# A change to a kernel

A Trainium2 kernel in raw Bass. Each change is traced through the code before it is run; then its result is given, and at the end why.

## The kernel

This version passes the check below. Parts that the changes do not touch are left out, as marked.

~~~python
import numpy as np
import concourse.bass as bass
from concourse import mybir
from contextlib import ExitStack
F32 = mybir.dt.float32
I32 = mybir.dt.int32
U32 = mybir.dt.uint32
ALU = mybir.AluOpType
ACT = mybir.ActivationFunctionType
AX = mybir.AxisListType
B, N, D = 4, 1024, 128
H = 16
HD = D // H
C = 32
P = 128
NOUT = (N + 2) // 3
L2 = -(-NOUT // C)
L1 = (N - C * L2) // C
T1 = C * L1
SKIP = (N - NOUT) - T1
NT = L1 + L2
ROWS = 3 * L2
# ... lines 23 to 25 left out
COLS = P * HD
HALF = COLS // 2
assert T1 + C * L2 == N and SKIP >= 0
U = 2
class Tokens:
    def __init__(self, name, rows, valid):
        self.name, self.rows = name, rows
        self.n = len(rows)
        self.need = (valid - E) // P + E
        self.tiles = -(-self.need // U) * U
        self.groups = [(4 * g, min(4 * g + 4, self.n)) for g in range(-(-self.n // 4))]
class Run:
    def __init__(self, t, first, n, g0, base):
        self.t, self.first, self.n, self.g0, self.base = t, first, n, g0, base
OTHERS = Tokens("others", [j for j in range(ROWS) if j % 3], 2 * B * (N // 3))
MIXED = Tokens("mixed", [j for j in range(ROWS) if j % 3 == 0], B * NOUT)
# ... lines 42 to 47 stand in the diff
    parts["ident"] = np.eye(P)
    parts["block"] = (p[:, None] // HD == p[None, :] // HD)
    parts["minus"] = -1.0 * parts["block"]
    parts["heads"] = (p[:, None] // HD == np.arange(H)[None, :])
    parts["diag8"] = (p[:, None] % HD == np.arange(HD)[None, :])
    parts["pair"] = np.concatenate([np.zeros((P, H)), parts["heads"], np.zeros((P, H))], 1)
    parts["before"] = (p[:, None] < p[None, :])
    parts["ones"] = np.ones((P, P))
    parts["mean"] = np.full((P, P), 1.0 / D)
    valid = row_valid()
    for t in (OTHERS, MIXED):
        v = valid[:, t.rows]
        parts["valid_" + t.name] = v
# ... lines 61 to 66 stand in the diff
    at, n = {}, 0
    for k, a in parts.items():
        at[k] = (n, n + a.shape[1])
        n += a.shape[1]
    return np.concatenate([np.asarray(a, np.float32) for a in parts.values()], 1), at
# ... lines 72 to 81 left out
NEED = [next(i for i in range(NT) if tile_of(i) == hi - 1) for lo, hi in GROUPS]
EARLY = 3
NORMED = {i: EARLY + i for i in range(NG - EARLY)}
def uses(i):
    found = []
    for n in range(EARLY, NG):
        ahead = NEED[n] - i
# ... lines 89 to 96 left out
    for n in range(2, NG):
        ahead = NEED[n] - i
# ... lines 99 to 122 left out
def ports():
# ... lines 124 to 129 left out
    first = list(count)
    for k, (kind, n) in enumerate(u for i in range(NT) for u in uses(i)):
        put(kind, n, 6 + k % 2)
    return at, first, count
PORT, PORT_FIRST, PORT_ALL = ports()
def spread(ap, *shape):
    return ap.to_broadcast([P, *shape])
def build(nc, a, out, xs, ys, scr):
    ctx = ExitStack()
    with ctx:
        def sb(name, shape, dt=F32):
            return ctx.enter_context(nc.sbuf_tensor(name, shape, dt))
        def sem(name):
# ... lines 143 to 148 stand in the diff
        eps = sb("eps", [P, 1])
        early = sb("early", [P, L2 * COLS])
        late0 = 7776
        x_at = [k * D for k in range(L1)] + [6144 + k * D for k in range(L2)]
        xr = [early[:, k:k + D] for k in x_at]
        xr1 = early[:, 0:L1 * D].rearrange("p (s d) -> p s d", s=L1)
        xr2 = early[:, 6144:6144 + L2 * D].rearrange("p (s d) -> p s d", s=L2)
# ... lines 156 to 169 left out
        assert ch_end == late0 and 6144 + L2 * D <= late0 and 4096 + L2 * D <= 6144
        qs = early[:, :].rearrange("p (s h x v) -> p s h x v", s=L2, h=2, v=4)
        xf = sb("xf", [P, ROWS, D])
# ... lines 173 to 201 left out
        s_cst, s_cst2, s_xf, s_wa = sem("s_const"), sem("s_const_rest"), sem("s_xf"), sem("s_attn_weights")
        s_x = [sem(f"s_x_part{k}") for k in range(3)]
        s_wl = sem("s_wout_lnw")
        s_zero, s_xfz = sem("s_zeros"), sem("s_xf_zeroed")
        s_st, s_mv, s_sd, s_rs, s_xn = sem("s_stats"), sem("s_mv"), sem("s_std"), sem("s_rstd"), sem("s_xn")
        s_lns, s_xna, s_xst, s_rows, s_rowz = (sem("s_ln_shift"), sem("s_xn_act"), sem("s_xn_stored"), sem("s_rows_in"),
                                               sem("s_rows_zeroed"))
        s_filled = [sem(f"s_filled{b}") for b in range(8)]
        s_taken = [sem(f"s_taken{b}") for b in range(8)]
        s_wge = sem("s_wge")
        s_sq, s_nm, s_rk, s_rke = sem("s_ksq"), sem("s_normmax"), sem("s_rk"), sem("s_rk_spread")
        s_gk, s_y, s_yk, s_p = sem("s_gk"), sem("s_y"), sem("s_yk"), sem("s_p")
        two = lambda n: [sem(f"{n}{h}") for h in (0, 1)]
# ... lines 215 to 217 left out
        s_bc = sem("s_bcopy")
        s_min, s_bin = sem("s_matrices_in"), sem("s_sums_in")
        s_mout, s_bout, s_sout = sem("s_m_out"), sem("s_b_out"), sem("s_s_out")
        s_cm, s_cb, s_ca = sem("s_chain_mul"), sem("s_chain_sums"), sem("s_chain_state")
        s_chout = sem("s_chain_out")
        s_vd, s_q = two("s_vd"), two("s_q")
        s_o, s_og, s_mu, s_od, s_osq, s_dw = (sem("s_o"), sem("s_og"), sem("s_mu"), sem("s_od"), sem("s_osq"),
                                              sem("s_dw"))
        s_var, s_sd2, s_rs2, s_at, s_x1 = sem("s_var"), sem("s_std2"), sem("s_rstd2"), sem("s_at"), sem("s_x1")
# ... lines 227 to 235 left out
        def take(n, dt=F32):
            k = next(k for k, r in enumerate(rooms) if r.shape[1] >= n)
            piece, rooms[k] = rooms[k][:, 0:n], rooms[k][:, n:]
            return piece if dt == F32 else piece.bitcast(dt)
        fb = {}
        assert ch_end + OTHERS.n * D + HALF <= L2 * COLS
        late = [early[:, ch_end + j * D:ch_end + (j + 1) * D] for j in range(OTHERS.n)]
        for t in (MIXED, OTHERS):
            q = {}
            fb[t.name] = q
            if t is OTHERS:
                q["back"] = take(t.n * D)
                rooms = [early[:, nm:2 * nm], early[:, 2 * nm + nb:2 * nm + 2 * nb]]
                q["rows"] = late
                q["shared"] = late
                held = (decayed.rearrange("p a b -> p (a b)"), vterm.rearrange("p a b -> p (a b)"),
                        state[:].rearrange("p a b -> p (a b)"))
# ... lines 253 to 262 stand in the diff
                q[name] = take(t.n * E)
            for name in ("r_nt", "r_ti", "r_ts", "r_one"):
                q[name] = take(E)
            q["r_tf"] = take(t.tiles)
            q["score"] = sb("score_" + t.name, [P, t.n])[:]
            for name in ("mx", "mw", "slot"):
                q[name] = take(t.n)
            q["idx"] = sb("slots_" + t.name, [P, t.n], I32)
            if t is MIXED:
                q["stats"] = stats[:, 0:t.n]
                q["mv"] = sb("mv_" + t.name, [P, t.n, 2])
                q["rstd"] = sb("rstd_" + t.name, [P, t.n])
            q["te"] = sb("te_" + t.name, [1, t.tiles // U * 4], I32)
        def xT_route(t, g):
            lo, hi = t.groups[g]
            return wnat_all[:, 0:(hi - lo) * P] if t is OTHERS else work_all[:, lo * P:hi * P]
        def xT_shared(t, g):
            lo, hi = t.groups[g]
            return work_all[:, 0:(hi - lo) * P] if t is OTHERS else work_all[:, lo * P:hi * P]
        at = {OTHERS.name: 4 * P, MIXED.name: MIXED.n * P}
        f_silu = {t.name: work_all[:, at[t.name]:at[t.name] + 4 * P] for t in (OTHERS, MIXED)}
# ... lines 284 to 292 stand in the diff
        xnT = [e_h[:].rearrange("p u f -> p (u f)"), e_hT[:].rearrange("p u f -> p (u f)")]
        yk_at = e_y[:].rearrange("p b u d -> p (b u d)")
        b_x, b_h = bank[6][:, 0:U * P], bank[7]
        def b_gu(run, b):
            return (bank[0], bank[1]) if b and run is not RUNS[1] else (bank[4], bank[5])
        def b_y(run):
            return bank[6][:, U * P:] if run is RUNS[1] else bank[2][:, 0:U * P]
        b_gate, b_up, b_tok = (bank[0], bank[2]), (bank[1], bank[3]), bank[7]
        def b_xT(t, g):
            return bank[6] if t is OTHERS else (bank[6], bank[3], bank[0])[g]
        b_rank = {OTHERS.name: (bank[4], bank[5]), MIXED.name: (bank[4], bank[5])}
        s_wf = sem("s_ffn_weights")
        s_we = sem("s_expert_weights")
        s_xz = sem("s_slots_zeroed")
        s_fst, s_fmv, s_fsd, s_frs, s_fn = (sem("s_f_stats"), sem("s_f_mv"), sem("s_f_std"), sem("s_f_rstd"),
                                            sem("s_f_normed"))
        s_lt, s_lx, s_lg, s_flc = sem("s_r_transposed"), sem("s_r_xT"), sem("s_logits"), sem("s_logits_out")
        s_ft, s_fx, s_fgu = sem("s_f_transposed"), sem("s_f_xT"), sem("s_f_gate_up")
        s_fsg, s_fh, s_fy, s_fa = sem("s_f_silu"), sem("s_f_h"), sem("s_f_y"), sem("s_f_added")
        s_link = sem("s_route_link")
        s_oh, s_rank, s_mx, s_score = sem("s_onehot"), sem("s_rank"), sem("s_max"), sem("s_score")
        s_idx, s_te, s_sc, s_scat = sem("s_slots"), sem("s_tile_experts"), sem("s_scaled"), {t: sem("s_scattered_" + t) for t in fb}
        s_ei, s_et, s_ex, s_eg, s_es = (two("s_e_in"), sem("s_e_transposed"), sem("s_e_xT"), sem("s_e_gate_up"),
# ... lines 316 to 327 stand in the diff
                Run(OTHERS, BESIDE, both - BESIDE, BESIDE, ((BESIDE + 1) // 2, BESIDE // 2)),
                Run(MIXED, 0, MIXED.tiles // U, both, ((BESIDE + 1) // 2 + both - BESIDE, BESIDE // 2))]
        block = ctx.enter_context(nc.Block())
# ... lines 331 to 336 left out
        NOG = len(OTHERS.groups)
# ... lines 338 to 351 left out
        def rows_of(ap, t, lo, hi):
            if t is MIXED:
                return ap[:, 3 * lo:3 * hi - 2:3, :]
            return ap[:, 3 * lo // 2:3 * hi // 2, :].rearrange("p (r q) d -> p r q d", q=3)[:, :, 1:3, :]
        def tiles_of(ap, t):
            if t is MIXED:
                return ap.rearrange("p (r d) -> p r d", d=D)
# ... lines 359 to 366 stand in the diff
            for k in range(looped, n):
                pair(0, k, n - 1 - k)
        REGION = ((0, L1), (L1, L2))
        def per_col(tile, k, n, h, w):
            x = slice(h * P // 2, (h + 1) * P // 2) if w == HD else slice(0, P)
            ap = steps[:, slice(tile, tile + 1) if type(tile) is int else bass.ds(tile, 1), k:k + n, x].rearrange("p t e x -> p (t e) x")
            return ap.unsqueeze(3).to_broadcast([P, n, P * 4 // w, w])
# ... lines 374 to 383 stand in the diff
                if type(i) is not int or i + k >= 2:
                    engine.wait_ge(s_et, i + (k + run.g0 - 1))
                elif run.g0:
                    engine.wait_ge(s_et, run.g0)
                engine.dma_start(e_in[:, k % 2], x_in[:, bass.ds(i * U + (k + run.first) * U, U), :]
                             ).then_inc(s_ei[k % 2], 16)
            def pair(i, k, ahead):
                if ahead > 2:
                    load(i, k + 3)
                engine.wait_ge(s_eo, i + (k + run.g0 + 2))
                engine.dma_start(y_out[:, bass.ds(i * U + (k + run.first) * U, U), :], e_y[:, k % 2]
                             ).then_inc(s_ew[k % 2], 16)
            for k in range(3):
                load(0, k)
            over_pairs(engine, run, pair)
        @block.sync
        def _(sp):
# ... lines 401 to 405 left out
            for b in range(B):
                sp.dma_start(xr1[b * C:(b + 1) * C, split:, :], x_tokens(b, split, L1)).then_inc(s_x[0], 16)
            for b in range(B):
                sp.dma_start(xr1[b * C:(b + 1) * C, 0:split, :], x_tokens(b, 0, split)).then_inc(s_x[1], 16)
            for b in range(B):
                sp.dma_start(xr2[b * C:(b + 1) * C, :, :], x_tokens(b, L1, NT)).then_inc(s_x[2], 16)
            sp.dma_start(cst[:, HEAD:], a["const"][:, HEAD:]).then_inc(s_cst2, 16)
# ... lines 413 to 419 left out
            sp.dma_start(lnw[:], a["ln_w"].rearrange("(h v o) -> v h o", v=HD, o=1),
                         allow_slow_non_contiguous=True).then_inc(s_wl, 16)
            sp.wait_ge(s_xfz, 1)
            n = 3 * SKIP
            last = N - ((C - 1) * ROWS - n)
            for b in range(B):
                g0 = b * C
                sp.dma_start(xf[g0:g0 + 1, n:, :], a["x"][b:b + 1, 0:ROWS - n, :]).then_inc(s_xf, 16)
# ... lines 428 to 430 left out
                sp.dma_start(xf[g0 + C - 1:g0 + C, 0:last, :], a["x"][b:b + 1, N - last:, :]).then_inc(s_xf, 16)
# ... lines 432 to 444 left out
            sp.wait_ge(s_xst, 16 * B * NG)
# ... lines 446 to 449 left out
            assert n % 3 == 0 and (last - 1) % 3 == 0
            for b in range(B):
                g0 = b * C
                xn = normed
                middle = xn[b, ROWS - n:(C - 1) * ROWS - n, :].rearrange("(g r) d -> g r d", r=ROWS)
                sp.dma_start(xa[g0:g0 + 1, n // 3:, :], xn[b:b + 1, 0:ROWS - n:3, :]).then_inc(s_rows, 16)
                sp.dma_start(xa[g0 + 1:g0 + C - 1, :, :], middle[:, 0::3, :]).then_inc(s_rows, 16)
                sp.dma_start(xa[g0 + C - 1:g0 + C, 0:(last + 2) // 3, :], xn[b:b + 1, N - last:N:3, :]).then_inc(s_rows, 16)
                sp.dma_start(late3[g0:g0 + 1, n // 3:, :, :], pairs_of(xn[b:b + 1, 0:ROWS - n, :])).then_inc(s_rows, 16)
                sp.dma_start(late3[g0 + 1:g0 + C - 1, :, :, :], pairs_of(middle)).then_inc(s_rows, 16)
# ... lines 460 to 469 stand in the diff
                        sp.wait_ge(s_state[h], L1 + 1)
                        sp.wait_ge(s_bp[h], L1 + 1)
                    sp.dma_start(gu.rearrange("p (e f) -> p e f", e=E), a["gate_up_proj"].rearrange("e p f -> p e f")
# ... lines 473 to 477 left out
                for h in (0, 1):
                    sp.wait_ge(s_state[h], sum(n + 1 for _, n in REGION[:r + 1]))
                sp.dma_start(scr["m"][r].rearrange("(b p) x -> p b x", p=P),
                             state[:].rearrange("p a (b x) -> p (a b) x", b=B // 2)).then_inc(s_mout, 16)
# ... lines 482 to 486 left out
                for vh in (0, 1):
                    sp.dma_start(ch_m[r][vh * B * H:(vh + 1) * B * H].rearrange("l j c i -> l (j c i)"),
# ... lines 489 to 491 left out
                sp.dma_start(scr["b"][r].rearrange("(b p) x -> p b x", p=P),
                             sums if r else b_out.rearrange("p (b x) -> p b x", b=B)).then_inc(s_bout, 16)
                sp.wait_ge(s_bout, 16 * (r + 1))
                for vh in (0, 1):
                    sp.dma_start(ch_b[r][vh * B * H:(vh + 1) * B * H].rearrange("l v c i -> l (v c i)"),
                                 scr["b"][r].rearrange("(l v) x -> l (v x)", v=HD)[:, vh * COLS:(vh + 1) * COLS]
                                 ).then_inc(s_bin, 16)
            for k in (0, 1):
                sp.sem_inc(s_ew[k], 16)
            sp.wait_ge(s_scat[OTHERS.name], 16 * OTHERS.n)
            pairs_in_out(sp, RUNS[0])
            run = RUNS[1]
            x_in, y_out = routed(run.t)
            def load_one(i):
                sp.wait_ge(s_et, i + run.g0)
                sp.dma_start(e_in[:, 0], x_in[:, bass.ds((i + run.first) * U, U), :]).then_inc(s_ei[0], 16)
            def store_one(i):
                sp.wait_ge(s_eo, i + (run.g0 + 2))
                sp.dma_start(y_out[:, bass.ds((i + run.first) * U, U), :], e_y[:, 0]).then_inc(s_ew[0], 16)
            load_one(0)
            load_one(1)
            with sp.Fori(2, run.n) as i:
                load_one(i)
                store_one(i - 2)
# ... lines 516 to 540 stand in the diff
            for dst, src in ((wqkv[:, 1], "Wk"), (wlow[:, 0], "Wf1"), (wlow[:, 1], "Wo1"), (wup[:, 0], "Wf2"),
                             (wup[:, 1], "Wo2"), (wgs[:], "Wg"), (wqkv[:, 2], "Wv"), (wqkv[:, 0], "Wq")):
                act.dma_start(dst, a[src]).then_inc(s_wa, 16)
            def route_xT(t, g):
                lo, hi = t.groups[g]
                act.wait_ge(s_lt, g + 1)
                S.activation(xT_route(t, g), b_xT(t, g)[:, 0:(hi - lo) * P], ACT.Copy).then_inc(s_lx, 1)
            def logits_out(t):
                act.wait_ge(s_lg, 1)
                S.activation(fb[t.name]["lg"], b_tok[:, 0:t.n * E], ACT.Copy).then_inc(s_flc, 1)
            def score(t):
                act.wait_ge(s_mx, 1 + (t is MIXED))
                S.activation(fb[t.name]["score"], fb[t.name]["mx"], ACT.Sigmoid).then_inc(s_score, 1)
            def row_std(t):
                q = fb[t.name]
                act.wait_ge(s_fmv, t.n)
                S.activation(q["rstd"][:], q["mv"][:, :, 1], ACT.Sqrt, bias=eps[:]).then_inc(s_fsd, 1)
            def std(lo, hi):
                act.wait_ge(s_mv, hi)
                S.activation(rstd[:, lo:hi], mv[:, lo:hi, 1], ACT.Sqrt, bias=eps[:]).then_inc(s_sd, 1)
# ... lines 561 to 567 left out
            def evict(kind, n, dst, func=ACT.Copy, cols=HALF, rows=P):
# ... lines 569 to 571 left out
                S.activation(dst, src, func).then_inc(s_taken[b], 1)
            def evict_slot(kind, n, k, func):
# ... lines 574 to 576 left out
                S.activation(slot(lo, hi, k), tiles3(bank[b], n), func).then_inc(s_taken[b], 1)
            def k_square(n):
                lo, hi = GROUPS[n]
                act.wait_ge(*taken("K", n))
                S.activation(slot(lo, hi, PP), slot(lo, hi, K), ACT.Square).then_inc(s_sq, 1)
# ... lines 582 to 584 left out
            def spread_rk(n):
# ... lines 586 to 590 left out
                S.activation(rks[:, 0:wide_of(n)].rearrange("p (s i) -> p s i", i=HD),
                             rk[:, lo * H:hi * H].unsqueeze(2).to_broadcast([P, (hi - lo) * H, HD]),
                             ACT.Copy).then_inc(s_rke, 1)
            def front(i):
                for kind, n in uses(i):
# ... lines 596 to 629 left out
                    if kind == "totals":
                        b, k = PORT[kind, n]
                        act.wait_ge(s_filled[b], k + 1)
                        S.activation(fb[OTHERS.name]["r_tot"].rearrange("p (e n) -> p e n", e=E),
                                     bank[b][:, 0:OTHERS.n * E].rearrange("p (n e) -> p e n", e=E),
                                     ACT.Copy).then_inc(s_taken[b], 1)
# ... lines 636 to 665 left out
            def shared(t):
                for g, (lo, hi) in enumerate(t.groups):
                    n, w = GA[t.name] + g, (hi - lo) * P
                    if t is OTHERS:
                        act.wait_ge(s_ft, n + 1)
                        S.activation(xT_shared(t, g), b_xT(t, g)[:, 0:w], ACT.Copy).then_inc(s_fx, 1)
                    for k in (0, 1):
# ... lines 673 to 675 left out
                        S.activation(f_silu[t.name][:, 0:w], b_gate[k][:, 0:w], ACT.Silu).then_inc(s_fsg, 1)
            act.sem_inc(s_uc[0], 1)
            act.sem_inc(s_uc[1], 1)
            def copy_sums(dst):
                for h in (0, 1):
                    act.wait_ge(s_ba[h], 1 + (NT if dst is ucopy else L1))
                    if dst is ucopy:
                        act.wait_ge(s_bp[h], NT + 1)
                S.activation(dst, ps[2][:], ACT.Copy).then_inc(s_bc, 1)
            for i in range(NT):
# ... lines 686 to 690 left out
                for h in (1, 0):
                    act.wait_ge(s_uterm[h], i + 1)
                    act.wait_ge(s_bp[h], i + 1)
                    S.activation(ucopy[:, h], bank[2 * h + 1], ACT.Copy).then_inc(s_uc[h], 1)
# ... lines 695 to 697 left out
            def copy_x(run, i, k, b):
                act.wait_ge(s_et, i + (k + run.g0 + 1))
                S.activation(e_xT[:, b], b_x.rearrange("p (u d) -> p u d", u=U), ACT.Copy).then_inc(s_ex, 1)
            def silu(run, i, k, u, b):
                act.wait_ge(s_eg, i * U + ((k + run.g0) * U + u + 1))
                if type(i) is not int or i + k + run.g0:
                    act.wait_ge(s_eh, i * U + ((k + run.g0 - 1) * U + u + 1))
                S.activation(e_sg[:, u], b_gu(run, b)[u][:, 0:F], ACT.Silu).then_inc(s_es, 1)
            def copy_h(run, i, k):
                act.wait_ge(s_eht, i + (k + run.g0 + 1))
# ... lines 708 to 714 stand in the diff
                    if ahead:
                        silu(run, i, k + 1, 0, (k + 1) % 2)
                    copy_h(run, i, k)
                    if ahead:
                        silu(run, i, k + 1, 1, (k + 1) % 2)
                    if ahead > 1:
                        copy_x(run, i, k + 2, k % 2)
                    copy_y(run, i, k, k % 2, i * 8 + 16 * (k // 2 + 1 + run.base[k % 2]))
                copy_x(run, 0, 0, 0)
                copy_x(run, 0, 1, 1)
                for u in range(U):
                    silu(run, 0, 0, u, 0)
                over_pairs(act, run, pair)
            act.sem_inc(s_eo, 1)
            shared(OTHERS)
            pairs(RUNS[0])
            turn = act.alloc_register("turn_act")
            run = RUNS[1]
# ... lines 733 to 760 left out
            with act.Fori(2, run.n + 1) as i:
                step(i, True, True)
            step(run.n + 1, False, True)
            if run.n + 2 < L2:
                act.reg_mov(turn, L1 + run.n + 1)
                with act.Fori(run.n + 2, L2 - 1) as i:
                    step(i, False, False)
                step(L2 - 1, False, False, more=False)
            S.activation(rstd2[:, 0:1], eps[:], ACT.Sqrt)
            for g, (lo, hi) in enumerate(QGROUPS):
                act.wait_ge(s_od, g + 1)
                S.activation(osq[:, lo * P:hi * P], od[:, lo * P:hi * P], ACT.Square).then_inc(s_osq, 1)
            act.wait_ge(s_var, 1)
            S.activation(rstd2[:], bank[3][:, 0:L2], ACT.Sqrt, bias=eps[:]).then_inc(s_sd2, 1)
            row_std(MIXED)
            for g in range(len(MIXED.groups)):
                route_xT(MIXED, g)
            logits_out(MIXED)
# ... lines 779 to 795 stand in the diff
        @block.gpsimd
        def _(pool):
            G.memset(zeros[:], 0.0).then_inc(s_zero, 1)
            G.memset(eps[:], LN_EPS).then_inc(s_zero, 1)
            G.memset(xf[:], 0.0).then_inc(s_xfz, 1)
            pool.wait_ge(s_wa, 128)
            G.tensor_copy(wge[:].rearrange("p (h i) -> p h i", i=HD),
                          wgs[:].unsqueeze(2).to_broadcast([P, H, HD])).then_inc(s_wge, 1)
# ... lines 804 to 813 stand in the diff
                for j in range(t.n):
                    scatter_tile(t, j)
            def gather(t, pairs):
                q = fb[t.name]
                for k in (0, 1):
                    pool.wait_ge(s_ew[k], 16 * (pairs[k] + 1))
# ... lines 820 to 826 stand in the diff
                pool.wait_ge(*taken("G", n))
                G.tensor_tensor(slot(lo, hi, PP), slot(lo, hi, Y), slot(lo, hi, K), ALU.mult).then_inc(s_gk, 1)
            def y_of(n):
# ... lines 830 to 832 left out
                G.tensor_tensor(slot(lo, hi, Y), slot(lo, hi, PP), slot(lo, hi, FF), ALU.mult).then_inc(s_y, 1)
            def y_keys(n):
# ... lines 835 to 839 left out
                G.tensor_tensor(tiles3(yk_at, n), slot(lo, hi, Y), slot(lo, hi, K), ALU.mult).then_inc(s_yk, 1)
            def p_of(n):
                lo, hi = GROUPS[n]
                pool.wait_ge(*taken("c", n))
                G.tensor_tensor(slot(lo, hi, PP), slot(lo, hi, PP), slot(lo, hi, Y), ALU.subtract).then_inc(s_p, 1)
# ... lines 845 to 858 left out
            def add_u_term(h, step):
                pool.wait_ge(s_uterm[h], step + 1)
                G.tensor_tensor(decayed[:, h], decayed[:, h], work[:, h, 1], ALU.add).then_inc(s_add[h], 1)
            for i in range(1, NT + 1):
                coming = NEED.index(i + 2) if i + 2 in NEED[2:] else None
                add_u_term(1, i - 1)
                if coming is not None:
# ... lines 866 to 869 left out
                if coming is not None:
                    y_of(coming)
                for h in (1, 0):
                    v_times_u(h, i - 1)
                if coming is not None:
                    y_keys(coming)
            first = NT + 2
            pool.wait_ge(s_xz, 64)
            pool.wait_ge(s_idx, 1)
            for m in range(1, 2 * C):
                r, i = (m - 1) // C, (m - 1) % C
                pool.wait_ge(s_bin, 32 * (r + 1))
                if m > 2:
                    pool.wait_ge(s_ca, m - 2 + (m - 3) // C + 1)
                G.tensor_copy(ch_pr[:, m % 2, :, :, HD], ch_b[r][:, :, i, :]).then_inc(s_cb, 1)
# ... lines 885 to 888 left out
            G.dma_start(scr["s"].rearrange("(l i) x -> l i x", i=HD),
                        ch_s[:, :, 0:C, :].rearrange("l i c v -> l i (c v)")).then_inc(s_sout, 16)
            pool.wait_ge(s_sout, 16)
            pool.wait_ge(s_scat[OTHERS.name], 16 * OTHERS.n)
            G.dma_start(state[:].rearrange("p v (b x) -> p (v b) x", b=B),
                        scr["s"].rearrange("(g q) x -> q g x", q=P)).then_inc(s_chout, 16)
            turn = pool.alloc_register("turn_pool")
            pool.wait_ge(s_scat[OTHERS.name], 16 * OTHERS.n)
# ... lines 897 to 899 left out
            with pool.Fori(0, L2) as i:
                tile = i + L1
                for h in (0, 1):
                    pool.wait_ge(s_state[h], i + (first + 1))
# ... lines 904 to 907 left out
                for h in (0, 1):
                    pool.wait_ge(s_state[h], i + (first + 2))
                    G.tensor_tensor(qs[:, bass.ds(i, 1), h].rearrange("p s x v -> p (s x) v"),
                                    state[:, h].rearrange("p (x v) -> p x v", v=4),
                                    qT[:, bass.ds(G.snap(i * P), P)].unsqueeze(2).to_broadcast([P, P, 4]),
                                    ALU.mult).then_inc(s_q[h], 1)
# ... lines 914 to 922 stand in the diff
            def settle():
                dve.wait_ge(s_link, chained[0])
            def later(ins):
# ... lines 926 to 930 left out
            def row_stats(t):
                q = fb[t.name]
                dve.wait_ge(s_x1, L2)
                for j, row in enumerate(t.rows):
                    V.bn_stats(q["stats"][:, j], xf[:, row]).then_inc(s_fst, 1)
# ... lines 936 to 938 left out
            def row_norm(t):
                q = fb[t.name]
# ... lines 941 to 944 left out
                    V.tensor_scalar(q["rows"][j], xf[:, row], q["mv"][:, j, 0:1], q["rstd"][:, j:j + 1], ALU.subtract,
                                    ALU.mult).then_inc(s_fn, 1)
            def route_part(part):
# ... lines 948 to 956 left out
                if part == 0:
                    dve.wait_ge(s_cst2, 16)
# ... lines 959 to 1012 left out
                if part == 9:
# ... lines 1014 to 1016 left out
                    V.tensor_tensor(q["idx"][:], q["slot"], c["spare_" + t.name], ALU.add).then_inc(s_idx, 1)
            def te_of(q):
                return q["r_te"][0:1].rearrange("p (m e) -> p m e", e=E)
            def route(t):
# ... lines 1021 to 1036 left out
                V.tensor_tensor(oh, oh, c["valid_" + t.name].unsqueeze(2).to_broadcast(full), ALU.mult).then_inc(s_oh, 1)
# ... lines 1038 to 1060 left out
                V.tensor_tensor(q["idx"][:], q["slot"], c["spare_" + t.name], ALU.add).then_inc(s_idx, 1)
# ... lines 1062 to 1075 left out
            def shared_add(t, g):
                lo, hi = t.groups[g]
                dve.wait_ge(s_fy, GA[t.name] + g + 1)
                V.tensor_tensor(rows_of(xf, t, lo, hi), rows_of(xf, t, lo, hi), tiles_of(b_tok[:, 0:(hi - lo) * D], t),
                                ALU.add).then_inc(s_fa, 1)
            def gate(run, i, k, b):
                if type(i) is not int or i + k + run.g0:
                    dve.wait_ge(s_eht, i + (k + run.g0))
                for u in range(U):
                    dve.wait_ge(s_es, i * U + ((k + run.g0) * U + u + 1))
# ... lines 1086 to 1138 left out
            dve.wait_ge(s_x[0], 16 * B)
# ... lines 1140 to 1144 left out
            dve.wait_ge(s_x[1], 16 * B)
            dve.wait_ge(s_x[2], 16 * B)
# ... lines 1147 to 1167 left out
            def update(h, tile, done, w, used=None):
# ... lines 1169 to 1173 left out
                V.tensor_tensor(decayed[:, h], ps[h][:, 1], decayed[:, h], ALU.add).then_inc(s_add[h], 1)
# ... lines 1175 to 1177 left out
                V.tensor_tensor(state[:, h], ps[h][:, 0], decayed[:, h], ALU.add).then_inc(s_state[h], 1)
            def begin(h):
                V.tensor_copy(bank[2 * h].rearrange("p (x w) -> p x w", w=HD),
                              c["diag8"].unsqueeze(1).to_broadcast([P, P // 2, HD])).then_inc(s_state[h], 1)
# ... lines 1182 to 1191 left out
            def next_state(h, i, dst):
                dve.wait_ge(s_term[h], i + 1)
                dve.wait_ge(s_add[h], i + 1)
                V.tensor_tensor(dst, bank[2 * h], decayed[:, h], ALU.add).then_inc(s_state[h], 1)
# ... lines 1196 to 1228 left out
            dve.wait_ge(s_rows, 16 * 6 * B)
            dve.wait_ge(s_xf, 16 * 3 * B)
# ... lines 1231 to 1234 left out
            for j in range(OTHERS.n):
                if j == 4 * HALF // D:
                    dve.wait_ge(s_mout, 32)
                V.tensor_scalar(q["scaled"][j], q["shared"][j], q["score"][:, j:j + 1], None, ALU.mult
                                ).then_inc(s_sc, 1)
# ... lines 1240 to 1252 left out
            for r, n in ((0, C), (1, C - 1)):
# ... lines 1254 to 1258 left out
                for i in range(n):
                    m = r * C + i + 1
                    dve.wait_ge(s_ca, m + r)
                    V.tensor_tensor(ch_pr[:, m % 2, :, :, 0:HD], ch_m[r][:, :, i, :].rearrange("p j i -> p i j").unsqueeze(1)
                                    .to_broadcast([P, 4, HD, HD]), ch_s[:, :, i, :].rearrange("p j v -> p v j")
                                    .unsqueeze(2).to_broadcast([P, 4, HD, HD]), ALU.mult).then_inc(s_cm, 1)
                    dve.wait_ge(s_cm, m)
                    dve.wait_ge(s_cb, m)
                    V.tensor_reduce(ch_s[:, :, i + 1, :].rearrange("p i v -> p v i"), ch_pr[:, m % 2], AX.X,
                                    ALU.add).then_inc(s_ca, 1)
# ... lines 1269 to 1302 left out
            for g, (lo, hi) in enumerate(QGROUPS):
# ... lines 1304 to 1308 left out
            for g, (lo, hi) in enumerate(QGROUPS):
                dve.wait_ge(s_at, g + 1)
                for s in range(lo, hi):
                    V.scalar_tensor_tensor(xf[:, 3 * s], psum(4 + g, lo, hi)[:, s - lo], rstd2[:, s:s + 1], xf[:, 3 * s],
                                           ALU.mult, ALU.add).then_inc(s_x1, 1)
            row_stats(MIXED)
            row_norm(MIXED)
            route(MIXED)
            shared_add(MIXED, 0)
            for g in range(1, len(MIXED.groups)):
# ... lines 1319 to 1325 stand in the diff
            def pair(i, k, ahead):
# ... lines 1327 to 1336 stand in the diff
                b, k = PORT[kind, n]
                if k:
                    pe.wait_ge(s_taken[b], k)
                return bank[b]
# ... lines 1341 to 1352 left out
            def project(kind, n):
                w = {"K": wqkv[:, 1], "V": wqkv[:, 2], "Q": wqkv[:, 0], "F": wfo[:, 0], "G": wge[:]}[kind]
                if kind == "G" and n == 0:
# ... lines 1356 to 1387 left out
            def xa_transposes(g):
                lo, hi = QGROUPS[g]
                pe.wait_ge(s_rows, 16 * 6 * B)
# ... lines 1391 to 1399 left out
            def row_transposes(g):
                lo, hi = OTHERS.groups[g]
                pe.wait_ge(s_rows, 16 * 6 * B)
# ... lines 1403 to 1416 left out
            def row_ranks(kind):
                pe.wait_ge(s_cst2, 16)
# ... lines 1419 to 1460 left out
            def rank(t):
# ... lines 1462 to 1465 left out
                T.matmul(totals[:, 0:t.n * E], c["ones"], fb[t.name]["oh"], start=True, stop=True).then_inc(s_rank, 1)
# ... lines 1467 to 1496 left out
            def shared(t):
# ... lines 1498 to 1504 left out
                for g, (lo, hi) in enumerate(t.groups):
# ... lines 1506 to 1516 left out
                    if n:
                        pe.wait_ge(s_fa, n)
# ... lines 1519 to 1555 left out
            def x_transposes(run, i, k, b, loaded):
                pe.wait_ge(s_ei[b], loaded)
                for u in range(U):
                    ins = T.transpose(b_x[:, u * P:(u + 1) * P], e_in[:, b, u], c["ident"])
                ins.then_inc(s_et, 1)
# ... lines 1561 to 1565 left out
            def h_transposes(run, i, k):
                for u in range(U):
                    pe.wait_ge(s_eh, i * U + ((k + run.g0) * U + u + 1))
# ... lines 1569 to 1572 left out
            def down(run, i, k, of):
                ex = [pe.snap(r, min_val=0, max_val=E - 1) for r in of]
                pe.wait_ge(s_eo, i + (k + run.g0 + 1))
# ... lines 1576 to 1581 left out
            def pairs(run):
                def loaded(i, k):
                    return i * 8 + 16 * (k // 2 + 1 + run.base[k % 2])
                def pair(i, k, ahead):
                    if ahead:
                        next_experts(run, i, k + 1)
                        gate_up(run, i, k + 1, (k + 1) % 2, 0)
                    h_transposes(run, i, k)
                    if ahead:
                        gate_up(run, i, k + 1, (k + 1) % 2, 1)
                    if ahead > 1:
                        x_transposes(run, i, k + 2, k % 2, loaded(i, k + 2))
                    down(run, i, k, now if ahead else then)
                pe.wait_ge(s_te, 1 + (run.t is MIXED))
                next_experts(run, 0, 0)
                pe.wait_ge(s_eo, run.g0 + 1)
                x_transposes(run, 0, 0, 0, loaded(0, 0))
                pe.wait_ge(s_ex, run.g0 + 1)
                x_transposes(run, 0, 1, 1, loaded(0, 1))
                for u in range(U):
                    gate_up(run, 0, 0, 0, u)
                over_pairs(pe, run, pair)
            pe.wait_ge(s_bc, 2)
            shared(OTHERS)
            pe.wait_ge(s_fa, NOG)
# ... lines 1607 to 1615 left out
            def step(i, begins, ends):
                forward(i, 0)
                if begins:
                    pe.wait_ge(s_eo, i + (run.g0 - 1))
# ... lines 1620 to 1629 left out
            pe.wait_ge(s_eo, run.g0 + 1)
# ... lines 1631 to 1653 left out
            pe.wait_ge(s_eo, run.g0 + run.n + 1)
# ... lines 1655 to 1677 left out
            pe.wait_ge(s_fa, GA[MIXED.name] + len(MIXED.groups))
# ... lines 1679 to 1687 left out
def kernel(**inputs):
# ... lines 1689 to 1698 left out
    xs = {t.name: nc.dram_tensor("xs_" + t.name, ((t.tiles + 1) * P, D), F32).ap() for t in (OTHERS, MIXED)}
    ys = {t.name: nc.dram_tensor("ys_" + t.name, ((t.tiles + 1) * P, D), F32).ap() for t in (OTHERS, MIXED)}
    scr = {"m": [nc.dram_tensor(f"chain_m{r}", (B * P, COLS // B), F32).ap() for r in (0, 1)],
           "b": [nc.dram_tensor(f"chain_b{r}", (B * P, COLS // B), F32).ap() for r in (0, 1)],
           "s": nc.dram_tensor("chain_s", (P * HD, C * 4), F32).ap()}
# ... lines 1704 to 1706 left out
~~~

## The check

Each version is built for the chip and then run in the instruction-level simulator with its race detector on. The run must end, and the outputs must be finite and agree with the reference within bounds. A version can fail by a data race, a semaphore race, a deadlock, NaN or inf, wrong values, a read of memory that it has not written, or a refusal by the build. The simulator fills memory that was never written with NaN and refuses most reads of bytes that still belong to an earlier tile. The race detector takes semaphore waits and drains, with what follows from them, as order. Queue order serves between TensorE's matmuls and transposes, except in the row-tile case below; on another engine it does not order a compute instruction's write after an earlier compute instruction's read, whatever the distance. It also counts as data races, when nothing orders them, two engines on one PSUM bank and 32-partition quadrant, reads included; two matmuls from different row tiles of one tiling mode into one bank and quadrant; and two Pool instructions in which different Q7 cores both read or both write the same 16 partitions, the cores being counted from each operand's start partition. A wait on an engine's compute instruction covers its earlier compute instructions. Most reads of SBUF or PSUM bytes last written under another tensor's name are refused, padding included.

## Change 1, to the kernel above

~~~diff
--- before.py
+++ after.py
@@ -42,6 +42,9 @@
 def row_valid():
     tok = 3 * L2 * (np.arange(P)[:, None] % C) - 3 * SKIP + np.arange(ROWS)[None, :]
     return (tok >= 0) & (tok < N)
+def tokens_of(t):
+    tok = 3 * L2 * (np.arange(P)[:, None] % C) - 3 * SKIP + np.asarray(t.rows)[None, :]
+    return np.where((tok >= 0) & (tok < N), N * (np.arange(P)[:, None] // C) + tok, 0)
 def constants():
     p = np.arange(P)
     parts = {}
@@ -61,6 +64,10 @@
         spare = np.where(v, 0, t.tiles * P + np.cumsum(~v.ravel()).reshape(v.shape) - 1)
         parts["spare_" + t.name] = spare
         assert (~v).sum() <= P
+    parts["token_mixed"] = tokens_of(MIXED)
+    at_rest = (P * np.arange(MIXED.tiles + 1)[None, :] + p[:, None]) % (2 * B * (N // 3))
+    within = at_rest % (2 * (N // 3))
+    parts["idle_mixed"] = N * (at_rest // (2 * (N // 3))) + 3 * (within // 2) + within % 2 + 1
     parts["prefer"] = np.tile(E - np.arange(E)[None, :], (P, 1))
     parts["steps128"] = np.tile(P * np.arange(OTHERS.n)[None, :], (P, 1))
     parts["tileno"] = np.tile(np.arange(OTHERS.tiles)[None, :], (P, 1))
@@ -143,6 +150,8 @@
             return ctx.enter_context(nc.semaphore(name))
         V, S, G, T = nc.vector, nc.scalar, nc.gpsimd, nc.tensor
         normed = nc.dram_tensor("normed", (B, N, D), F32).ap()
+        slots = nc.dram_tensor("slot_rows", ((MIXED.tiles + 1) * P, D + 1), F32).ap()
+        out_rows = out.rearrange("b n d -> (b n) d")
         cst = sb("cst", [P, CONST.shape[1]])
         c = {k: cst[:, lo:hi] for k, (lo, hi) in AT.items()}
         zeros = sb("zeros", [P, HALF])
@@ -253,10 +262,11 @@
                 q["scaled"] = [r[:, k * D:(k + 1) * D] for r in held for k in range(2 * HALF // D)][0:t.n]
                 q["lg"] = take(t.n * E)
             else:
-                rows, scaled = take(t.n * D), take(t.n * D)
+                rows, scaled = take(t.n * D), take(t.n * (D + 1))
                 q["rows"] = q["shared"] = [rows[:, j * D:(j + 1) * D] for j in range(t.n)]
-                q["scaled"] = [scaled[:, j * D:(j + 1) * D] for j in range(t.n)]
-                q["back"] = rows
+                q["sent"] = [scaled[:, j * (D + 1):(j + 1) * (D + 1)] for j in range(t.n)]
+                q["scaled"] = [r[:, 0:D] for r in q["sent"]]
+                q["token"] = scaled.rearrange("p (n d) -> p n d", d=D + 1)[:, :, D]
                 q["lg"] = take(t.n * E)
             q["r_te"], q["oh"] = take(t.tiles * E), take(t.n * E)
             for name in ("r_tot", "r_inc", "r_a", "r_keep"):
@@ -284,9 +294,11 @@
         f_h = {OTHERS.name: work_all[:, 8 * P:16 * P].rearrange("p (k x) -> p k x", k=2),
                MIXED.name: uv_all[:, 0:8 * P].rearrange("p (k x) -> p k x", k=2)}
         left = steps[:].rearrange("p a b c -> p (a b c)")[:, E * 3 * F:L1 * 5 * P]
-        assert 4 * U * P <= left.shape[1]
-        e_in, e_xT = (left[:, k * 2 * U * P:(k + 1) * 2 * U * P].rearrange("p (b u d) -> p b u d", b=2, u=U)
-                      for k in (0, 1))
+        assert 2 * U * (P + D + 1) <= left.shape[1]
+        e_row = left[:, 0:2 * U * (D + 1)].rearrange("p (b u d) -> p b u d", b=2, u=U)
+        e_in = e_row[:, :, :, 0:D]
+        e_xT = left[:, 2 * U * (D + 1):2 * U * (P + D + 1)].rearrange("p (b u d) -> p b u d", b=2, u=U)
+        e_to = sb("e_to", [P, 2, U], I32)
         e_y = sb("e_y", [P, 2, U, P])
         e_sg = rk[:].rearrange("p (u d) -> p u d", u=U)
         e_h, e_hT = sb("e_h", [P, U, F]), sb("e_hT", [P, U, F])
@@ -316,12 +328,11 @@
                                         sem("s_e_silu"))
         s_eh, s_eht, s_ehc, s_ey, s_eo, s_ew = (sem("s_e_h"), sem("s_e_h_transposed"), sem("s_e_hT"), sem("s_e_y"),
                                                 sem("s_e_out"), two("s_e_written"))
-        s_gat, s_fin, s_out = {t: two("s_gathered_" + t) for t in fb}, sem("s_final"), sem("s_out")
-        s_ends = sem("s_out_ends")
+        s_gat, s_fin, s_out = sem("s_gathered"), sem("s_final"), sem("s_out")
+        s_to, s_acc = sem("s_e_tokens"), two("s_e_added")
         SETS = (OTHERS, MIXED)
         TB = {OTHERS.name: 0, MIXED.name: OTHERS.n}
         GA = {OTHERS.name: 0, MIXED.name: len(OTHERS.groups)}
-        PARTS = ((0, MIXED.n // 2 + 1), (MIXED.n // 2 + 1, MIXED.n))
         both = OTHERS.tiles // U
         BESIDE = 12
         RUNS = [Run(OTHERS, 0, BESIDE, 0, (0, 0)),
@@ -359,8 +370,11 @@
             return ap.rearrange("p (r q d) -> p r q d", q=2, d=D)
         def over_pairs(engine, run, pair):
             n = run.n
-            looped = (n - 3) // 2 * 2
-            with engine.Fori(0, looped // 2) as half:
+            alone = 2 if run.t is MIXED else 0
+            looped = alone + (n - 3 - alone) // 2 * 2
+            for k in range(alone):
+                pair(0, k, n - 1 - k)
+            with engine.Fori(alone // 2, looped // 2) as half:
                 i = half * 2
                 for k in (0, 1):
                     pair(i, k, 3)
@@ -374,10 +388,9 @@
         def wide(ap, w):
             return ap.rearrange("p (e x w) -> p e x w", e=1, w=w)
         def routed(t):
+            if t is MIXED:
+                return slots.rearrange("(m p) d -> p m d", p=P), None
             return (xs[t.name].rearrange("(m p) d -> p m d", p=P), ys[t.name].rearrange("(m p) d -> p m d", p=P))
-        def middle_rows(b):
-            n = 3 * SKIP
-            return out[b, ROWS - n:(C - 1) * ROWS - n:3, :].rearrange("(g r) d -> g r d", r=L2)
         def pairs_in_out(engine, run):
             x_in, y_out = routed(run.t)
             def load(i, k):
@@ -460,10 +473,14 @@
                 sp.dma_start(late3[g0 + C - 1:g0 + C, 0:(last - 1) // 3, :, :],
                              pairs_of(xn[b:b + 1, N - last:N - 1, :])).then_inc(s_rows, 16)
             sp.wait_ge(s_zero, 2)
-            for t in SETS:
-                sp.dma_start(xs[t.name].rearrange("(m p) d -> p m d", p=P),
-                             zeros[:, 0:D].unsqueeze(1).to_broadcast([P, t.tiles + 1, D])).then_inc(s_xz, 16)
-                sp.dma_start(ys[t.name][t.tiles * P:, :], zeros[:, 0:D]).then_inc(s_xz, 16)
+            t = OTHERS
+            sp.dma_start(xs[t.name].rearrange("(m p) d -> p m d", p=P),
+                         zeros[:, 0:D].unsqueeze(1).to_broadcast([P, t.tiles + 1, D])).then_inc(s_xz, 16)
+            sp.dma_start(ys[t.name][t.tiles * P:, :], zeros[:, 0:D]).then_inc(s_xz, 16)
+            rows = slots.rearrange("(m p) d -> p m d", p=P)
+            sp.dma_start(rows[:, :, 0:D], zeros[:, 0:D].unsqueeze(1).to_broadcast([P, MIXED.tiles + 1, D])).then_inc(s_xz, 16)
+            sp.wait_ge(s_cst2, 16)
+            sp.dma_start(rows[:, :, D:], c["idle_mixed"].unsqueeze(2), allow_slow_non_contiguous=True).then_inc(s_xz, 16)
             for r in (0, 1):
                 if r:
                     for h in (0, 1):
@@ -516,25 +533,16 @@
             store_one(run.n - 2)
             store_one(run.n - 1)
             sp.wait_ge(s_scat[MIXED.name], 16 * MIXED.n)
-            pairs_in_out(sp, RUNS[2])
-            n = 3 * SKIP
-            last = N - ((C - 1) * ROWS - n)
-            sp.wait_ge(s_fin, 1)
-            for b in range(B):
-                g0 = b * C
-                sp.dma_start(out[b:b + 1, 1:ROWS - n, :], xf[g0:g0 + 1, n + 1:, :]).then_inc(s_out, 16)
-                for q in (1, 2):
-                    sp.dma_start(out[b, ROWS - n + q:(C - 1) * ROWS - n:3, :].rearrange("(g r) d -> g r d", r=L2),
-                                 xf[g0 + 1:g0 + C - 1, q::3, :]).then_inc(s_out, 16)
-                    sp.dma_start(out[b:b + 1, N - last + q:N:3, :],
-                                 xf[g0 + C - 1:g0 + C, q:last:3, :]).then_inc(s_out, 16)
-            for part, (lo, hi) in enumerate(PARTS):
-                sp.wait_ge(s_fin, 2 + part)
-                for b in range(B):
-                    sp.dma_start(middle_rows(b)[:, lo:hi, :], xf[b * C + 1:b * C + C - 1, 3 * lo:3 * hi - 2:3, :]
-                                 ).then_inc(s_out, 16)
-            sp.wait_ge(s_out, 16 * 7 * B)
-            sp.wait_ge(s_ends, 16 * 2 * B)
+            x_in, _ = routed(MIXED)
+            run = RUNS[2]
+            for k in range(run.n):
+                sp.wait_ge(s_et, k + run.g0 - 1 if k >= 2 else run.g0)
+                if k >= 2:
+                    sp.wait_ge(s_to, k - 1)
+                sp.dma_start(e_row[:, k % 2], x_in[:, k * U:(k + 1) * U, :]).then_inc(s_ei[k % 2], 16)
+            sp.wait_ge(s_out, 16 * 3 * B)
+            for k in (0, 1):
+                sp.wait_ge(s_acc[k], 16 * U * ((RUNS[2].n + 1 - k) // 2))
         @block.scalar
         def _(act):
             act.dma_start(cst[:, 0:HEAD], a["const"][:, 0:HEAD]).then_inc(s_cst, 16)
@@ -708,7 +716,13 @@
                 S.activation(e_hT[:], b_h.rearrange("p (u x) -> p u x", u=U), ACT.Copy).then_inc(s_ehc, 1)
             def copy_y(run, i, k, b, written):
                 act.wait_ge(s_ey, i + (k + run.g0 + 1))
-                act.wait_ge(s_ew[b], written)
+                if run.t is MIXED:
+                    if type(i) is int and i + k < 2:
+                        act.wait_ge(s_ew[b], 16 * (1 + run.base[b]))
+                    else:
+                        act.wait_ge(s_acc[b], i * (8 * U) + 16 * U * (k // 2))
+                else:
+                    act.wait_ge(s_ew[b], written)
                 S.activation(e_y[:, b], b_y(run).rearrange("p (u d) -> p u d", u=U), ACT.Copy).then_inc(s_eo, 1)
             def pairs(run):
                 def pair(i, k, ahead):
@@ -779,17 +793,21 @@
             score(MIXED)
             act.wait_ge(s_score, 2)
             q = fb[MIXED.name]
+            S.activation(q["token"], c["token_mixed"], ACT.Copy).then_inc(s_sc, 1)
             for j in range(MIXED.n):
                 S.activation(q["scaled"][j], q["rows"][j], ACT.Copy, scale=q["score"][:, j:j + 1]).then_inc(s_sc, 1)
             shared(MIXED)
-            pairs(RUNS[2])
             n = 3 * SKIP
             last = N - ((C - 1) * ROWS - n)
-            act.wait_ge(s_fin, 3)
+            act.wait_ge(s_fin, 1)
+            act.wait_ge(s_fa, GA[MIXED.name] + len(MIXED.groups))
             for b in range(B):
                 g0 = b * C
-                act.dma_start(out[b:b + 1, 0:1, :], xf[g0:g0 + 1, n:n + 1, :]).then_inc(s_ends, 16)
-                act.dma_start(out[b:b + 1, N - last:N:3, :], xf[g0 + C - 1:g0 + C, 0:last:3, :]).then_inc(s_ends, 16)
+                act.dma_start(out[b:b + 1, 0:ROWS - n, :], xf[g0:g0 + 1, n:, :]).then_inc(s_out, 16)
+                act.dma_start(out[b, ROWS - n:(C - 1) * ROWS - n, :].rearrange("(g r) d -> g r d", r=ROWS),
+                              xf[g0 + 1:g0 + C - 1, :, :]).then_inc(s_out, 16)
+                act.dma_start(out[b:b + 1, N - last:, :], xf[g0 + C - 1:g0 + C, 0:last, :]).then_inc(s_out, 16)
+            pairs(RUNS[2])
         def pool_tt(dst, src, tile, k, h, w):
             tile = tile if type(tile) is int else G.snap(tile)
             return G.tensor_tensor(wide(dst, w), wide(src, w), per_col(tile, k, 1, h, w), ALU.mult)
@@ -804,10 +822,11 @@
             G.memset(xa_all, 0.0).then_inc(s_rowz, 1)
             G.memset(early[:, late0:late0 + OTHERS.n * D], 0.0).then_inc(s_rowz, 1)
             def scatter_tile(t, j):
-                q = fb[t.name]
-                pool.wait_ge(s_sc, TB[t.name] + j + 1)
-                G.indirect_dma_start(xs[t.name], bass.IndirectOffsetOnAxis(ap=q["idx"][:, j:j + 1].bitcast(U32), axis=0),
-                                     q["scaled"][j], None).then_inc(s_scat[t.name], 16)
+                q, m = fb[t.name], t is MIXED
+                pool.wait_ge(s_sc, TB[t.name] + j + 1 + m)
+                G.indirect_dma_start(slots if m else xs[t.name],
+                                     bass.IndirectOffsetOnAxis(ap=q["idx"][:, j:j + 1].bitcast(U32), axis=0),
+                                     q["sent" if m else "scaled"][j], None).then_inc(s_scat[t.name], 16)
             def scatter(t):
                 pool.wait_ge(s_xz, 64)
                 pool.wait_ge(s_idx, 1 + (t is MIXED))
@@ -820,7 +839,7 @@
                 for j in range(t.n):
                     G.indirect_dma_start(q["back"][:, j * D:(j + 1) * D], None, ys[t.name],
                                          bass.IndirectOffsetOnAxis(ap=q["idx"][:, j:j + 1].bitcast(U32), axis=0)
-                                         ).then_inc(s_gat[t.name][int(t is MIXED and j >= PARTS[1][0])], 16)
+                                         ).then_inc(s_gat, 16)
             def gate_keys(n):
                 lo, hi = GROUPS[n]
                 pool.wait_ge(*taken("rk", n))
@@ -914,9 +933,24 @@
             pool.wait_ge(s_o, NQ)
             gather(OTHERS, RUNS[2].base)
             scatter(MIXED)
-            pool.wait_ge(s_fa, GA[MIXED.name] + len(MIXED.groups))
-            m = RUNS[2].n
-            gather(MIXED, (RUNS[2].base[0] + (m + 1) // 2, RUNS[2].base[1] + m // 2))
+            run = RUNS[2]
+            def tokens(i, k):
+                pool.wait_ge(s_et, i + (k + run.g0 + 1))
+                if type(i) is not int or i + k >= 2:
+                    pool.wait_ge(s_acc[k % 2], i * (8 * U) + 16 * U * (k // 2))
+                G.tensor_copy(e_to[:, k % 2], e_row[:, k % 2, :, D]).then_inc(s_to, 1)
+            def pair(i, k, ahead):
+                if ahead:
+                    tokens(i, k + 1)
+                pool.wait_ge(s_to, i + (k + 1))
+                pool.wait_ge(s_eo, i + (k + run.g0 + 2))
+                for u in range(U):
+                    G.indirect_dma_start(out_rows, bass.IndirectOffsetOnAxis(ap=e_to[:, k % 2, u:u + 1].bitcast(U32), axis=0),
+                                         e_y[:, k % 2, u], None, compute_op=ALU.add).then_inc(s_acc[k % 2], 16)
+            pool.wait_ge(s_out, 16 * 3 * B)
+            tokens(0, 0)
+            for k in range(run.n):
+                pair(0, k, run.n - 1 - k)
         @block.vector
         def _(dve):
             chained = [0]
@@ -1319,7 +1353,7 @@
                 for k in (0, 1):
                     shared_h(MIXED, g, k)
                 shared_add(MIXED, g)
-            dve.wait_ge(s_gat[OTHERS.name][0], 16 * OTHERS.n)
+            dve.wait_ge(s_gat, 16 * OTHERS.n)
             V.tensor_tensor(rows_of(xf, OTHERS, 0, OTHERS.n), rows_of(xf, OTHERS, 0, OTHERS.n),
                             tiles_of(fb[OTHERS.name]["back"], OTHERS), ALU.add).then_inc(s_fin, 1)
             gate(RUNS[2], 0, 0, 0)
@@ -1327,10 +1361,6 @@
                 if ahead:
                     gate(RUNS[2], i, k + 1, (k + 1) % 2)
             over_pairs(dve, RUNS[2], pair)
-            for part, (lo, hi) in enumerate(PARTS):
-                dve.wait_ge(s_gat[MIXED.name][part], 16 * (hi - lo))
-                V.tensor_tensor(rows_of(xf, MIXED, lo, hi), rows_of(xf, MIXED, lo, hi),
-                                tiles_of(fb[MIXED.name]["back"][:, lo * D:hi * D], MIXED), ALU.add).then_inc(s_fin, 1)
         @block.tensor
         def _(pe):
             def port(kind, n):
~~~

### Trace

1. Hunks in order.
- `tokens_of`, `token_mixed`, `idle_mixed`: new columns in `cst`.
- DRAM `slots` with D+1 columns, and the view `out_rows`.
- MIXED `scaled` widens to D+1 with a strided `token` view; MIXED `back` goes.
- `e_row` (pitch D+1) replaces `e_in`; `e_xT` moves; `e_to` is new.
- `s_gat` becomes one semaphore; `s_ends` and `PARTS` go; `s_to` and `s_acc[0..1]` come.
- `over_pairs` peels two MIXED pairs; `routed` returns `slots`.
- sync: new zeroing, new RUNS[2] loads, final waits.
- scalar: `copy_y` waits, token copy, output DMAs moved before `pairs(RUNS[2])`.
- gpsimd: MIXED scatter into `slots`, then accumulate DMAs into `out`. vector: final MIXED add removed.

2. Geometry. NOUT = 342, L2 = 11, L1 = 21, SKIP = 682 - 672 = 10, ROWS = 33, MIXED.n = 11, OTHERS.n = 22. The definition of E is left out; E = 8 serves as an example, giving MIXED need 10 + 8 = 18 tiles and run.n = 9.

3. Do indices stay in `out` and distinct? `at_rest % 2728` gives `within` up to 681, so the token is at most 3·340 + 1 + 1 = 1022, never a multiple of 3. A filled slot holds a multiple-of-3 token, since ROWS and 3·SKIP are multiples of 3. With 18 tiles the idle rows stay below 2728 and do not wrap. Even with more tiles, 128 consecutive values are distinct inside one DMA, and a wrapped pair would lie about 21 tiles apart, where the `s_acc` chain orders them. The Trainium skill's DMA page warns that repeated indices in one accumulating DMA lose additions; none repeat. Padding rows have token 0 but their `spare` index starts at `t.tiles * P`, a tile that RUNS[2] never loads. Idle rows are zero, so silu(0)·0 through the experts adds zero.

4. Who writes `slots` before it is read? `rows[:, :, 0:D]` and `rows[:, :, D:]` cover every column of every tile, spare included. The second reads `idle_mixed` after `sp.wait_ge(s_cst2, 16)`, whose DMA the same queue issued earlier. Shapes are [P, 19, 1] both sides, about 152 short runs per engine, far below 65,535. `s_xz` receives four increments, 64, matching `pool.wait_ge(s_xz, 64)`. The scatter then overwrites used rows and sync waits `s_scat` 176 before loading. Closed.

5. Token column. `S.activation(q["token"], c["token_mixed"], ACT.Copy)` raises `s_sc` first, to 23; row j raises it to 24 + j. `TB + j + 1 + m` is 22 + j + 2, equal. Act reaches the constant through `s_score`, `s_mx` and DVE's wait on `s_cst2`. Values up to 4095 are exact in fp32. OTHERS has m = False, so its thresholds are unchanged. The widened `take` adds 11 columns and shifts later pieces; the rooms are in left-out lines, so whether they fit cannot be formed.

6. `e_row`. It takes 2·2·129 = 516 columns and `e_xT` 512: 1028 against 1024 before, inside `left` by its assert. L1·5·P = 13440 bounds `left`; E·3·F cannot be formed here. RUNS 0 and 1 use `e_in` as a view of pitch 129, and the transposes still read 128 contiguous fp32. Column D is unread until RUNS[2] loads whole rows. Net semaphores: four `s_gat` become one, `s_ends` goes, three come, one fewer. `e_to` adds 16 bytes and the constants about 120; the total cannot be formed.

7. `over_pairs` for n = 9: alone 2, looped = 2 + 4//2·2 = 6; trips k = 0, 1, then half = 1, 2 (i = 2, 4), then 6, 7, 8. All indices 0..8 occur once, and act, PE and DVE share the routine. OTHERS has alone = 0 as before.

8. `copy_y`. Indices 0 and 1 wait `s_ew[b]` at 16·(1 + base), every earlier store plus the seed. Index 2 waits `s_acc[0]` at 2·16 = 32, which is pair 0's two DMAs. Index 5 (i = 4, k = 1) waits `s_acc[1]` at 64, pairs 1 and 3. Index 8 waits 16·2·4 = 128, pairs 0, 2, 4, 6. Could a later DMA fill the count? Pair m's accumulates follow `s_eo` m + g0 + 2, raised by that very copy, so no.

9. Sync loads. k = 0, 1 wait `s_et` run.g0, so no earlier transpose still reads. k = 2 waits `s_et` g0 + 1 and `s_to` 1: pair 0's transposes and its token copy are done. k = 8 waits g0 + 7 and 7, pair 6's. `s_ei` rises by 16 per load, matching `loaded`.

10. Pool. `tokens` waits `s_et` k + g0 + 1, which follows PE's wait on `s_ei`, so the load has landed. It waits `s_acc[k % 2]` before rewriting `e_to`: for k = 2, 32, when pair 0's DMAs have finished with the offsets. Before the accumulate, `s_to` k + 1 orders the Q7 tensor_copy against descriptor generation, and `s_eo` orders `e_y`. The copy fp32 to int32 is SBUF to SBUF, legal on GpSimd, and accumulate is a SWDGE feature.

11. Is there a cycle? PE in pair k needs load k + 2, which needs tokens k. Pool issues tokens k in its pair k - 1, after accumulates k - 2, which need `copy_y` k - 2. PE has by then issued down k - 2 and down k - 1. No cycle. Before that, act waits `s_fin` 1 and all `s_fa`; DVE raises `s_fin` after `s_gat`, which Pool's OTHERS gather raises before `scatter(MIXED)`. The waits that Pool and act need for this come from work already issued. Pool then waits `s_out` 192, issued by act before `pairs(RUNS[2])`. The chain advances.

12. Base output. ROWS - n = 3, the middle is 30·33 = 990 rows, last = 31: 3 + 990 + 31 = 1024. Three DMAs per batch, 16·3·B, match both waits. DVE has finished xf by `s_fin` and `s_fa`, and the removed MIXED add leaves no later writer. Accumulation starts only after `pool.wait_ge(s_out, 16 * 3 * B)`.

13. Accumulates of u = 0 and u = 1, or of neighbouring pairs, can be in flight together. The DMA page warns that accumulates beside another access of the same bytes lose writes; step 3 shows different rows. If the detector took a whole tensor as destination it would report this, and the printed lines do not tell. The unordered MIXED and OTHERS scatters are plain writes, so they support row-wise tracking without proving it for the read part.

14. Final waits: parity 0 needs 32·((9 + 1)//2) = 160, parity 1 needs 32·4 = 128. Five and four pairs were issued. Closed.

15. Weighing: no certain fault was found. The riskiest access is the accumulate into `out_rows`; `pool.wait_ge(s_out, 16 * 3 * B)` closes it against the base rows and distinct indices close it against its peers. Remaining doubt is the detector's treatment of overlapping accumulates and the unseen room sizes. The forecast is a pass.

Verdict before the run: it passes the check (chance of passing: 74 in 100).

### Result

The version passed the check. It also gave the right result on a Trainium2 chip.

## Why change 1 passed

A near version failed with a data race:

~~~text
RaceCondition: Single-core race (core 0)
READ(out) without proper synchronization with prior op WRITE(out) that updates s_e_added0 to 16, but this READ only waited on s_e_added0 >= 0. Both are SDMA packets (numbered per (queue, engine) ring, over the whole run, in the order their producers registered them): prior is packet #57 on SWDGE queue 0 (qPoolDynamic) engine 8; current is packet #58 on SWDGE queue 0 (qPoolDynamic) engine 8: same ring (engine 8), but no packet from #57 up to (not including) #58 carries DMB, and a bit on the later packet itself orders nothing before it. Remedy: DMB on the earlier packet (or one between them) if  [cut]
[cut]
~~~

From that version to this one (the hunks that bear on the fault; 8 others are left out):

~~~diff
--- before.py
+++ after.py
@@ -66,5 +66,7 @@
         assert (~v).sum() <= P
     parts["token_mixed"] = tokens_of(MIXED)
-    parts["idle_mixed"] = 3 * (p[:, None] // 2) + p[:, None] % 2 + 1
+    at_rest = (P * np.arange(MIXED.tiles + 1)[None, :] + p[:, None]) % (2 * B * (N // 3))
+    within = at_rest % (2 * (N // 3))
+    parts["idle_mixed"] = N * (at_rest // (2 * (N // 3))) + 3 * (within // 2) + within % 2 + 1
     parts["prefer"] = np.tile(E - np.arange(E)[None, :], (P, 1))
     parts["steps128"] = np.tile(P * np.arange(OTHERS.n)[None, :], (P, 1))
@@ -482,7 +478,8 @@
                          zeros[:, 0:D].unsqueeze(1).to_broadcast([P, t.tiles + 1, D])).then_inc(s_xz, 16)
             sp.dma_start(ys[t.name][t.tiles * P:, :], zeros[:, 0:D]).then_inc(s_xz, 16)
-            sp.wait_ge(s_idle, 2)
-            sp.dma_start(slots.rearrange("(m p) d -> p m d", p=P),
-                         idle_row[:].unsqueeze(1).to_broadcast([P, MIXED.tiles + 1, D + 1])).then_inc(s_xz, 16)
+            rows = slots.rearrange("(m p) d -> p m d", p=P)
+            sp.dma_start(rows[:, :, 0:D], zeros[:, 0:D].unsqueeze(1).to_broadcast([P, MIXED.tiles + 1, D])).then_inc(s_xz, 16)
+            sp.wait_ge(s_cst2, 16)
+            sp.dma_start(rows[:, :, D:], c["idle_mixed"].unsqueeze(2), allow_slow_non_contiguous=True).then_inc(s_xz, 16)
             for r in (0, 1):
                 if r:
~~~

The easiest break was two accumulate DMAs in flight naming one row of `out`. Pool issues u = 0 and u = 1 of a pair with no wait between, and the last two pairs can overlap too, since no `tokens` wait precedes the last pair. Each reads its destination and writes it back later; the Trainium skill's DMA page says nothing holds the bytes in between.

The row numbers keep it right. `at_rest` counts `P * np.arange(MIXED.tiles + 1)[None, :] + p[:, None]`, modulo 2728, so idle slots of tiles less than 21 apart get different rows, whose token number within its batch is 1 or 2 modulo 3. Filled slots carry tokens that are multiples of 3 within their batch. With the trace's example of E = 8 (its line is left out) there are 19·128 = 2432 slots, below the 2728 rows; with more tiles a wrapped pair would lie about 21 tiles apart, where the `s_acc` chain orders them.

The near version had one column, `3 * (p[:, None] // 2) + p[:, None] % 2 + 1`, and broadcast `idle_row` over all tiles. Idle slots at the same p in two tiles then named one row. Its message reports a READ of `out` against a prior WRITE that updates `s_e_added0`, waited only to 0: likely the u = 0 and u = 1 DMAs of one even pair. The message adds that the shared ring does not order this read after that write without DMB.

Idle rows appear to add zero, so lost updates there would probably not change values on a chip; not run.

The trace in hindsight. The forecast was right. Step 3 decided it: idle rows differ across tiles less than 21 apart and avoid the filled slots' rows. Step 13 is partly false: it lets neighbouring pairs be in flight together, but `tokens(0, k + 1)` waits on `s_acc` for pair k - 1 before pair k's accumulates are issued, so only the last two pairs can overlap; the verdict does not change. The recounts hold: 176, 24 + j, 1028, and 3 + 990 + 31 = 1024, and for the example of E = 8 also 160 and 128. Step 13's open doubt, whether the detector takes all of `out` as one destination, is settled: this version passes with overlapping accumulates to different rows, while the near one was refused for shared rows. Step 5's room sizes, step 6's E·3·F and step 2's E = 8 rested on left-out lines; the pass settles that the build accepts the space. Step 11's claim that the earlier waits come from issued work also leaned on unseen lines.

To carry over. When a scatter becomes an accumulating DMA into the final output, check that all DMAs that can be in flight together name different rows, including the rows assigned to empty slots that add only zero.
